# A change to a kernel

A Trainium2 kernel in raw Bass. Each change is traced through the code before it is run; then its result is given, and at the end why.

## The inputs

From the reference program:

~~~python
kernel_name = 'mk_gnn_resnorm_d2_gnn_r8_73b5a0'
~~~

The reference program's inputs, by name, type and shape:

~~~text
x: float32 [12500, 128]
src: int32 [200000]
dst: int32 [200000]
L0_gnn_W_heads: float32 [8, 128, 64]
L0_gnn_a_heads: float32 [8, 128]
L0_gnn_gamma_h: float32 [8, 64]
L0_gnn_beta_h: float32 [8, 64]
L0_gnn_W_out: float32 [512, 128]
L0_gnn_a_out: float32 [256]
L0_gnn_gamma_o: float32 [128]
L0_gnn_beta_o: float32 [128]
L0_gnn_W_res: float32 [128, 128]
L0_gnn_b_res: float32 [128]
L1_gnn_Wl0: float32 [128, 128]
L1_gnn_Wr0: float32 [128, 128]
L1_gnn_b0: float32 [128]
L1_gnn_g0: float32 [128]
L1_gnn_be0: float32 [128]
L1_gnn_rm0: float32 [128]
L1_gnn_rv0: float32 [128]
L1_gnn_Wl1: float32 [128, 128]
L1_gnn_Wr1: float32 [128, 128]
L1_gnn_b1: float32 [128]
L1_gnn_g1: float32 [128]
L1_gnn_be1: float32 [128]
L1_gnn_rm1: float32 [128]
L1_gnn_rv1: float32 [128]
~~~

## The kernel

This version passes the check below. Parts that the changes do not touch are left out, as marked.

~~~python
from contextlib import ExitStack
import numpy as np
import concourse.bass as bass
from concourse import mybir
F32 = mybir.dt.float32
I32 = mybir.dt.int32
I16 = mybir.dt.int16
BF16 = mybir.dt.bfloat16
ALU = mybir.AluOpType
ACT = mybir.ActivationFunctionType
AX = mybir.AxisListType.X
ds = bass.ds
# ... lines 13 to 15 left out
H = 8
DH = 64
NP_ = 125
NT = N // NP_
TC = 4
CH = TC * NP_
NC = N // CH
EP = 128
TH = 8
PAIRS = TH // 2
SB = -(-E // (2 * TH * EP))
# ... lines 27 to 31 left out
WIN = 22
# ... lines 33 to 41 left out
KB = 64
SLOTS = 32
GP = KB * SLOTS // EP
TP = 7
GT = GP + TP
LT_ = 18
# ... lines 48 to 54 left out
LV = 2 * GT + TP
# ... lines 56 to 66 left out
    def __init__(self, eng, sem, base=0):
        self.eng, self.sem, self.base, self.k = eng, sem, base, 0
# ... lines 69 to 129 left out
def gnn_kernel(nc, x, src_t, dst_t, dst, W_heads, a_heads, gamma_h, beta_h, W_out, a_out, gamma_o, beta_o,
               W_res, b_res, Wl0, Wr0, b0, g0, be0, rm0, rv0, Wl1, Wr1, b1, g1, be1, rm1, rv1, out):
    ctx = ExitStack()
    with ctx:
# ... lines 134 to 154 left out
        list_src = dram("list_src", (NT, GP * EP), BF16)
        list_dst = dram("list_dst", (NT, EP, GT), BF16)
# ... lines 157 to 180 left out
        oh = sb("oh", [EP, 2, TH, WIN])
# ... lines 182 to 266 left out
        table1 = den[0:NP_, 0:KB * D3 // 2].bitcast(BF16).rearrange("p (k n) -> p k n", k=KB)
# ... lines 268 to 272 left out
        before_j = sb("before_j", [128, LT_, LT_], BF16)
# ... lines 274 to 281 left out
        earlier = den[0:EP, 11400:11400 + ET // 2].bitcast(BF16)
        tile_max = part(acc, SB, 7424, 2 * TH)
        tile_lt = part(acc, SB, 10240, NT, 2 * TH)
        tile_n = part(acc, SB, 7460, NT)
        iota_p = stg[:, 0, 0:128]
        e_both = sb("e_both", [128, 2])
        broken = sb("broken", [128, 2])
        roff1 = sb("roff1", [128, 1])
        dst_off = sb("dst_off", [128, 1])
        gen_f = sb("gen_f", [1, 2])
        gen_i = sb("gen_i", [1, 2], I32)
        def carve(at):
            def take(p, dims, dt=F32):
                n = int(np.prod(dims))
                words = n if dt in (F32, I32) else -(-n // 2)
                v = acc[0:p, at[0]:at[0] + words]
                at[0] += words
                assert at[0] <= H * SW
                v = v if dt == F32 else v.bitcast(dt)
                names = "abc"[:len(dims)]
                v = v[:, 0:n]
                if len(dims) == 1:
                    return v
                return v.rearrange(f"p ({' '.join(names)}) -> p {' '.join(names)}", **dict(zip(names, dims)))
            return take
        take = carve([12544])
        le = take(128, (LT_, COLS), BF16)
        (e_rank, e_a, e_cum, e_u, e_w, e_t, e_g, e_p, e_cnt, e_most) = (take(128, (LT_,)) for _ in range(10))
        e_in, e_np = (take(128, (LT_,), BF16) for _ in range(2))
        e_vals = take(128, (LT_, 4), BF16)
# ... lines 312 to 318 stand in the diff
        e_rhs = take(128, (LT_, LV + 1), BF16)
        o_src = take(128, (GP,), BF16)
        o_src_t = take(GP, (EP,), BF16)
        o_dst = take(128, (GT + 1,), BF16)
        o_idf = take(128, (TP,))
        o_idx = take(128, (TP,), I32)
        rel_all = acc[0:EP, 17000:17000 + ET]
        cur_all = acc[0:EP, 18600:18600 + NPAIR]
        e_all = acc[0:128, 12544 + LT_ * COLS // 2:12544 + 4352]
        take = carve([12544])
        h_rows = take(128, (GP, D3), BF16)
        h_prow = [take(128, (TP, D3), BF16) for _ in range(2)]
        h_x, h_h, h_z = ([take(NP_, (D,)) for _ in range(2)] for _ in range(3))
        h_ag = take(NP_, (D,))
        h_aT, h_hT = take(128, (NP_,)), take(128, (NP_,))
        h_idx = [take(128, (TP,), I32) for _ in range(2)]
        h_dst = [take(128, (GT + 1,), BF16) for _ in range(2)]
        h_dstm = take(128, (GT + 1,), BF16)
        h_zp = [take(NP_, (D3,), BF16) for _ in range(2)]
        h_zr = take(NP_, (D,))
        z_parts = [rows_all[0:NP_, u * (TC * D3 // 2):(u + 1) * (TC * D3 // 2)].bitcast(BF16).rearrange("p (t n) -> p t n", t=TC)
                   for u in range(4)]
        def fin_parts(e, u, table):
            return table1[:, ds((e + u) * TC, TC), :] if table else z_parts[u % 4]
        z_rest = rows_all[0:NP_, 2 * TC * D3:2 * TC * D3 + TC * D].rearrange("p (t n) -> p t n", t=TC)
        oh_src = [rhs[0:NP_, :, :, :].rearrange("p a t n -> p (a t n)")[:, u * (EP * GP // 2):(u + 1) * (EP * GP // 2)]
                  .bitcast(BF16).rearrange("p (g s) -> p g s", g=GP) for u in range(2)]
        h_src = [rows_all[0:NP_, u * (EP * GP // 2):(u + 1) * (EP * GP // 2)].bitcast(BF16) for u in range(2)]
# ... lines 347 to 349 left out
        oh_dst1 = rows_all[:, 2 * TH * ROW0:2 * TH * ROW0 + (GT * NP_ + 1) // 2].bitcast(BF16)[:, 0:GT * NP_].rearrange("p (g n) -> p g n", g=GT)
        oh_dst = [stg[:, :, :].rearrange("p b n -> p (b n)").bitcast(BF16)[:, 0:GT * NP_].rearrange("p (g n) -> p g n", g=GT),
# ... lines 352 to 356 left out
        psa = psb("psa", [128, 4, 512])
# ... lines 358 to 360 left out
        p_src_t = psa[0:GP, 3, 128:192].bitcast(BF16)
# ... lines 362 to 366 left out
        alone = sem("alone")
# ... lines 368 to 390 left out
        adx_ready = sem("adx_ready")
        exp_arg = sem("exp_arg")
        wgt_ready = sem("wgt_ready")
        den_ps = sem("den_ps")
        rhs_ready = sem("rhs_ready")
        sums_ps = sem("sums_ps")
        sums_used = sem("sums_used")
        dve_w = sem("dve_w")
        dve_r = sem("dve_r")
        fl_ps = sem("fl_ps")
        fl_sb = sem("fl_sb")
        fl_out = [sem(f"fl_out{i}") for i in range(FB)]
        fl_free = sem("fl_free")
        den_clear = sem("den_clear")
        rng_done = sem("rng_done")
        def phase_sems(name, plain, primed=()):
            S = {k: sem(f"{name}_{k}") for k in tuple(plain) + tuple(primed)}
            S["primed"] = [S[k] for k in primed]
            return S
        n_x = phase_sems("n_x", ("in0", "in1", "in2", "in3", "xps", "row", "out0", "out1"), ("xsb", "mps", "msb", "stored"))
        n_bn = phase_sems("n_bn", ("in0", "in1", "bc"), ("row", "stat"))
        n_msg = phase_sems("n_msg", ("in0", "in1", "bc", "out0", "out1", "scored", "own"), ("nrm", "mps", "zt", "tps", "row", "stored"))
        den_sems = phase_sems("n_d", ("cp", "dif", "ex", "parts", "rs"), ("ps", "dn", "tps", "rt"))
        n_den = [dict(den_sems, turn=k + 1, base=k * NC) for k in range(2)]
        norm_plain = ("in0", "in1", "in2", "in3", "xps", "acp", "row", "out0", "out1",
                      "var", "std", "own_b")
        n_fin = phase_sems("n_f0", norm_plain, ("xsb", "mps", "msb", "stored"))
# ... lines 418 to 424 stand in the diff
        h_out = [sem(f"h_out{u}") for u in range(2)]
        act_l = sem("act_l")
        dup_l = sem("dup_l")
        block = ctx.enter_context(nc.Block())
        ENGINES = 5
        def phase_end(eng, k):
            eng.drain().then_inc(phase, 1)
            eng.wait_ge(phase, ENGINES * k)
        def node_ranges(eng, spec, run, after=None):
            def rounds(s0, v, lo, hi):
                of = gen_i[0:1, 0:1] if spec.get("rest") else lohi[0:1, ds(v + 2 * NS, 1)]
                longest = eng.value_load(of, min_val=1, max_val=N + WIN)
                with eng.Fori(0, longest, WIN) as w0:
                    run(s0, v, lo, hi, w0)
            if spec["parts"]:
                with eng.Fori(0, NS) as s:
                    lo = eng.value_load(lohi[0:1, ds(s + NS, 1)], min_val=0, max_val=2 * SB - RING)
                    hi = eng.value_load(lohi[0:1, ds(s, 1)], min_val=1, max_val=2 * SB - RING + 1)
                    rounds(s * SN, s, lo, hi)
                    if after:
                        after(s)
            elif spec.get("rest"):
                rounds(0, WHOLE, 0, eng.value_load(gen_i[0:1, 1:2], min_val=1, max_val=SB))
            else:
                rounds(0, WHOLE, 0, TRIPS)
        def halves(eng, spec, lo, hi, nxt, front, main):
            slots = spec["slots"]
# ... lines 452 to 468 left out
        MAX_ROUNDS = NS * (SN // WIN + 1) + 3 * (N // WIN + 2)
        MAX_BLOCKS = (SB + 1) * MAX_ROUNDS
        MAX_HALVES = 2 * MAX_BLOCKS
# ... lines 472 to 474 left out
        def value(eng, reg, most=MAX_HALVES):
            return eng.snap(reg, min_val=1, max_val=most)
# ... lines 477 to 482 left out
        def sums(half, q, h):
            return psa[:, q, 0:h * WIN] if h > 1 else psa[:, half, q * WIN:(q + 1) * WIN]
# ... lines 485 to 519 left out
        def lists_ps(v):
            return psa[:, 3, v * GT:min((v + 1) * GT, LV)]
        def pool_pass(eng, spec, ni, nk, fst):
            def run(s0, v, lo, hi, w0):
                eng.reg_mov(fst, 1)
                with eng.Fori(lo, hi, spec["step"]):
                    i = count(eng, ni, MAX_BLOCKS)
                    for slot in range(spec["slots"]):
# ... lines 528 to 530 left out
                        for j in range(slot * TH, slot * TH + TH):
                            if j % 2 == 0:
                                eng.wait_ge(sums_ps, k * PAIRS + (j % TH // 2 + 1))
                                eng.sem_inc(alone, 1)
# ... lines 535 to 541 left out
        def pool_step(eng, layer):
            n0 = NT * layer
            def gathers(e, k):
                u = k % 2
                eng.wait_ge(h_in["idx"][u], (e + n0) * 8 + 16 * (k // 2 + 1))
                if later(e, k):
                    eng.wait_ge(hyb["seg"], e + (n0 + k - 1))
                    eng.sem_inc(alone, 1)
# ... lines 550 to 565 left out
        def pool_fin(eng):
# ... lines 567 to 574 left out
            by_four_from_table(eng, KB // (4 * TC), store, stored)
        @block.gpsimd
        def _(eng):
# ... lines 578 to 607 left out
            eng.affine_select(out=before_j[:, :, :], in_=before_j[:, :, :], compare_op=ALU.is_gt, fill=0.0, base=0,
                              pattern=[[1, LT_], [-1, LT_]], channel_multiplier=0).then_inc(cst, 1)
# ... lines 610 to 627 left out
            eng.sem_inc(lst["read"], 1)
# ... lines 629 to 651 left out
        def sp_pass(eng, spec, regs, bases, lists=None):
# ... lines 653 to 655 left out
            def list_load(c):
                n = count(eng, lists, MAX_BLOCKS)
                at = eng.value_load(tstart[0:1, ds(c, 1)], min_val=0, max_val=ET - LT_)
                eng.wait_ge(lst["read"], n)
                eng.sem_inc(alone, 1)
                eng.dma_start(le, edges_d[:, ds(at, LT_), :]).then_inc(lst["in"], 16)
# ... lines 662 to 686 left out
            def run(s0, v, lo, hi, w0):
# ... lines 688 to 699 left out
                def main(b, slot, next_front):
                    if slot == 0:
                        count(eng, nb, MAX_BLOCKS)
# ... lines 703 to 709 left out
                    eng.wait_ge(rows_in[spec["name"]][slot], value(eng, nb) * (16 * TH))
# ... lines 711 to 728 left out
            for slot in range(spec["slots"]):
                eng.wait_ge(idx_in[slot], value(eng, ni) * 16)
            eng.sem_inc(alone, 1)
        def sp_step(eng, layer):
            n0 = NT * layer
            def lists(e, k):
# ... lines 735 to 737 left out
                eng.dma_start(h_src[u], list_src[ds(e + k, 1), :].to_broadcast([NP_, EP * GP])).then_inc(h_in["lists"][u], 16)
                if before:
                    eng.wait_ge(hyb["ohd"], n + (k - 1))
                eng.dma_start(h_dst[u][:, 0:GT], list_dst[ds(e + k, 1), :, :].rearrange("o p t -> p (o t)")
# ... lines 742 to 759 left out
        def sp_node(eng, S, first, second=None):
# ... lines 761 to 769 left out
        def _(eng):
# ... lines 771 to 789 left out
            load(a_bc[:, :, :], a_heads.rearrange("(o h) j -> o h j", o=1).to_broadcast([128, H, 2 * DH]))
# ... lines 791 to 805 left out
            load(basei, base_d.rearrange("(o v) q -> o (v q)", o=1).to_broadcast([EP, NV * NPAIR]))
# ... lines 807 to 820 left out
            load(ao_bc, a_out.rearrange("(o r j) -> o r j", o=1, r=2).to_broadcast([NP_, 2, D]))
# ... lines 822 to 841 left out
            for k, (Wl, Wr, vectors) in enumerate(((Wl0, Wr0, (b0, g0, be0, rm0, rv0)), (Wl1, Wr1, (b1, g1, be1, rm1, rv1)))):
                load(wl_s[:, k, :], Wl)
                load(wr_s[:, k, :], Wr)
                for i, vec in enumerate(vectors):
                    load(vrow[:, k, i, :], vec.rearrange("(o n) -> o n", o=1).to_broadcast([128, D]))
# ... lines 847 to 851 left out
            for layer, spec in enumerate((S0, S1)):
                for k in range(0, KB, KB // 4) if layer else ():
                    rows_k = t_parts[layer][AHEAD + k * NP_:AHEAD + (k + KB // 4) * NP_, :]
                    load(table1[:, k:k + KB // 4, :], rows_k.rearrange("(k p) n -> p k n", p=NP_))
                sp_pass(eng, spec, regs, bases)
                eng.wait_ge(sp_in, 16 * n_in[0])
                phase_end(eng, 9 + 2 * layer)
                by_step(eng, sp_step(eng, layer))
                phase_end(eng, 10 + 2 * layer)
        LOADS_1 = 16 * 11
        LOADS_T = 16 * 13
        LOADS_4 = LOADS_T + 32
        LOADS_7 = LOADS_4 + 16 * (2 + 14 + 1)
        def act_lists(eng, regs):
            nli, nst, nev, na, at = regs
            for r in (nli, nst, nev, na):
                eng.reg_mov(r, 0)
            def squares(first):
                n = count(eng, nli, MAX_BLOCKS) if first else value(eng, nli, MAX_BLOCKS)
                tiles = range(LT_ // 2) if first else range(LT_ // 2, LT_)
                link = DynLinks(eng, act_l, na)
                if first:
                    eng.wait_ge(lst["pos"], n)
                    eng.wait_ge(lst["sc"], n)
                for j in tiles:
                    last = eng.activation(e_pos[:, j, :], iota_p[:, :], ACT.Square, bias=e_p[:, j:j + 1])
                link(last)
                half = e_pos[:, tiles[0]:tiles[-1] + 1, :]
                link(eng.activation(half, half, ACT.Relu, bias=ones[:, 0:1], scale=-1.0))
# ... lines 881 to 896 stand in the diff
                eng.sem_inc(lst["ev"], 1)
                eng.dma_start(list_dst[ds(c, 1), :, :].rearrange("o p t -> p (o t)"), o_dst[:, 0:GT]).then_inc(lst["out"], 16)
            def store_idx(blk):
                n = count(eng, nst, MAX_BLOCKS)
                c = two_before(eng, at, blk)
                eng.wait_ge(lst["tp"], n)
                link = DynLinks(eng, act_l, na)
                link(eng.activation(o_src_t, p_src_t, ACT.Copy))
# ... lines 905 to 915 stand in the diff
                if h == 1:
                    eng.wait_ge(oh_ready, f)
                    eng.activation(ohb[:, half, :, :], oh[:, half, :, :], ACT.Copy).then_inc(ohb_ready, 1)
                eng.wait_ge(oht_ps, f)
                eng.activation(oht[:, :, :], p_oht[0:WIN, :, 0:EP], ACT.Copy).then_inc(oht_sb, 1)
            def main(b, slot, next_front):
                half, blk = slot % 2, block_of(spec, b, slot)
                m = count(eng, nm, MAX_HALVES)
                eng.wait_ge(exp_arg, m)
                eng.activation(wgt[:, half, :, 0:h], s_d[:, :, 0:h], ACT.Exp).then_inc(wgt_ready, 1)
                next_front()
                if lists and half == 0:
# ... lines 928 to 934 stand in the diff
                for i in range(NCHUNK):
                    u = i % FB
                    eng.wait_ge(fl_ps, s * NCHUNK + (i + 1))
                    eng.wait_ge(fl_free, s * NCHUNK + (i + 1))
                    eng.activation(stg[:, u, :], psa[:, u, 0:CH], ACT.Copy).then_inc(fl_sb, 1)
            node_ranges(eng, spec, lambda s0, v, lo, hi, w0: halves(eng, spec, lo, hi, nxt, front, main), after)
            if lists:
                for b in range(SB, NT + 2):
# ... lines 943 to 950 stand in the diff
                eng.wait_ge(lst["out"], value(eng, lists[2], MAX_BLOCKS) * 48 + 48)
                eng.sem_inc(alone, 1)
        def act_clear(eng, h):
            eng.activation(den[0:h, 0:NW], zeros[0:h, 0:1].to_broadcast([h, NW]), ACT.Copy).then_inc(den_clear, 1)
        def act_den(eng, S, h):
            def copy(e, u):
                eng.wait_ge(S["ps"], e + (S["base"] + u + 1))
                eng.activation(dslot[0:h, u, :], den[0:h, ds((e + u) * CH, CH)], ACT.Copy).then_inc(S["cp"], 1)
            by_chunk(eng, copy)
        def act_reciprocals(eng, S, h):
            eng.wait_ge(S["dif"], S["turn"])
            eng.activation(rest[:, 0:NT * h], rest[:, 0:NT * h], ACT.Exp, scale=-1.0).then_inc(S["ex"], 1)
            eng.wait_ge(S["parts"], S["turn"])
            def chunk_parts(e, u):
                eng.wait_ge(S["tps"], e + (S["base"] + u + 1))
                eng.activation(rslot[:, u, :, 0:3 * h], rparts[:, ds((e + u) * TC, TC), 0:3 * h],
                               ACT.Copy).then_inc(S["rs"], 1)
            def turned(e, u):
                eng.wait_ge(S["tps"], e + (S["base"] + u + 3))
                eng.activation(recT[0:3 * h, ds((e + u) * CH, CH)].rearrange("p (t n) -> p t n", t=TC),
                               p_turn[u][0:3 * h, 0:TC, 0:NP_], ACT.Copy).then_inc(S["rt"], 1)
            by_chunk(eng, chunk_parts, turned)
        def act_node(eng, S):
            def copies(e, u):
                eng.wait_ge(S["xps"], e + (u + 1))
                eng.wait_ge(S["mps"], e + (u + 1))
                eng.activation(xT[:, u % 2, :], psc[:, u % 2, 0:CH], ACT.Copy).then_inc(S["xsb"], 1)
# ... lines 978 to 988 left out
            by_lagged_pairs(eng, KB // (4 * TC), round_)
        def act_step(eng, layer):
            n0 = NT * layer
            def own_copy(e, k):
                eng.wait_ge(hyb["turn"], e + (n0 + k + 3))
                eng.wait_ge(hyb["mps"], e + (n0 + k + 2))
                eng.activation(h_hT, psc[:, 1, 2 * D:2 * D + NP_], ACT.Copy).then_inc(hyb["ht"], 1)
            def evict(e, k, g):
                eng.wait_ge(hyb["gps"], (e + n0) * GP + (k * GP + g + 1))
                eng.activation(h_rows[:, g, :], psa[:, g % 4, 0:D3], ACT.Copy).then_inc(hyb["ev"], 1)
# ... lines 999 to 1011 left out
            def step(e, t):
                gather, node = there(e, t), there(e, t - 2)
                for g in range(GP):
                    if gather:
                        evict(e, t, g)
                    if node and g == 7:
                        own_copy(e, t - 2)
                    if node and layer and g == GP - 1:
# ... lines 1020 to 1027 left out
        def _(eng):
# ... lines 1029 to 1033 left out
            eng.activation(identb[:, :], ident[:, :], ACT.Copy)
            eng.activation(selb[:, :, :], sel[:, :, :], ACT.Copy)
            eng.activation(onesb[:, :], ones[0:3, 0:128], ACT.Copy)
            eng.activation(upb[:, :], up[:, :], ACT.Copy)
            phase_end(eng, 1)
            S = n_x
            def copy_x(e, u):
                eng.wait_ge(S["mps"], e + (u + 1))
                eng.wait_ge(S["xps"], e + (u + 1))
                eng.activation(xT[:, u % 2, :], psc[:, u % 2, 0:CH], ACT.Copy).then_inc(S["xsb"], 1)
# ... lines 1044 to 1053 left out
            def add_bias(e, u):
                eng.wait_ge(S["mps"], e + (u + 3))
                eng.wait_ge(S["tps"], e + (u + 1))
                eng.activation(mT[u], psa[0:D, u, 0:CH], ACT.Identity, bias=bcol[:, 0:1]).then_inc(S["zt"], 1)
            def copy_rows(e, u):
                eng.wait_ge(S["tps"], e + (u + 3))
                eng.wait_ge(S["stored"], e + (u + 1))
                eng.activation(rowb[:, u, :, 0:D], psa[0:NP_, 2 + u, 0:TC * D].rearrange("p (t n) -> p t n", t=TC),
                               ACT.Copy).then_inc(S["row"], 1)
# ... lines 1063 to 1081 left out
        def pe_pass(eng, spec, regs, lists=None):
# ... lines 1083 to 1085 left out
            def turn_sources():
                n = value(eng, lists, MAX_BLOCKS)
                eng.wait_ge(lst["ev"], n)
                eng.wait_ge(lst["ix"], n)
                eng.transpose(p_src_t, o_src, identb[:, :]).then_inc(lst["tp"], 1)
            def bucket_counts():
                n = count(eng, lists, MAX_BLOCKS)
                eng.wait_ge(lst["oh"], n)
                for j in range(LT_):
                    last = eng.matmul(psa[:, 2, 0:KB], upb[:, :], e_oh[:, j, :], start=(j == 0), stop=(j == LT_ - 1))
                last.then_inc(lst["lt"], 1)
            def rest_counts():
                n = value(eng, lists, MAX_BLOCKS)
                eng.wait_ge(lst["nps"], n)
                eng.matmul(psa[:, 2, KB:KB + 1], up[:, :], e_nps, start=True, stop=True).then_inc(lst["lt2"], 1)
            def scatter(n):
                eng.wait_ge(lst["ohp"], n)
                eng.wait_ge(lst["rhs"], n)
                for j in range(LT_):
                    last = eng.matmul(psa[:, 3, 0:LV], e_pos[:, j, :], e_rhs[:, j, 0:LV], start=(j == 0), stop=(j == LT_ - 1))
                last.then_inc(lst["sc"], 1)
            def front(b, slot, first):
# ... lines 1108 to 1111 left out
                eng.wait_ge(ohb_ready, value(eng, nf))
# ... lines 1113 to 1117 left out
            def scores(half):
                f = value(eng, nf)
                eng.wait_ge(oht_sb, f)
                count(eng, nwins[half], MAX_HALVES)
                eng.wait_ge(adw_in[half], value(eng, nwins[half]) * (16 * PAIRS))
# ... lines 1123 to 1127 left out
            def main(b, slot, next_front):
                half = slot % 2
                if slot == 0:
                    count(eng, nb, MAX_BLOCKS)
# ... lines 1132 to 1135 left out
                else:
                    eng.wait_ge(oh_ready, value(eng, nf))
                    eng.wait_ge(rows_in[spec["name"]][slot], value(eng, nb) * (16 * TH))
                if spec["count"]:
                    for j in range(TH):
                        last = eng.matmul(p_dens[half][0:hd, (j // 2) * WIN:(j // 2 + 1) * WIN], wgt[:, half, j, 0:hd],
                                          oh[:, half, j, :], start=(j % 2 == 0), stop=(j % 2 == 1))
                    last.then_inc(den_ps, 1)
                next_front()
                for q in range(PAIRS):
# ... lines 1146 to 1150 left out
                    for j in (2 * q, 2 * q + 1):
                        right = rhs[:, half, j, 0:h * WIN] if spec["weighted"] else oh[:, half, j, :]
# ... lines 1153 to 1158 left out
                if lists and half == 1:
                    rest_counts()
                    scatter(value(eng, lists, MAX_BLOCKS))
            def after(s):
                eng.wait_ge(rng_done, s + 1)
                for i in range(NCHUNK):
                    p, ck, u = i % HP, i // HP, i % FB
                    eng.wait_ge(fl_sb, s * NCHUNK + (i + 1))
                    for r in range(2):
                        last = eng.matmul(psa[r * DH:(r + 1) * DH, u, 0:CH], wz[:, 2 * p + r, :],
# ... lines 1169 to 1181 left out
            for c in TAIL_LISTS if lists else ():
# ... lines 1183 to 1185 left out
                scatter(value(eng, lists, MAX_BLOCKS))
            if lists:
                eng.reg_add(lists, lists, 1)
                turn_sources()
                scatter(value(eng, lists, MAX_BLOCKS))
                eng.reg_add(lists, lists, 1)
                turn_sources()
        def pe_step(eng, layer):
# ... lines 1194 to 1211 left out
            def gather(e, k, g):
# ... lines 1213 to 1215 left out
                if g >= 4 or there(e, k - 1):
                    eng.wait_ge(hyb["ev"], n * GP + (k * GP + g - 3))
                for q in range(4):
                    last = eng.matmul(psa[q * SLOTS:(q + 1) * SLOTS, g % 4, 0:D3],
# ... lines 1220 to 1222 left out
            def segment(e, k, g):
                u, n = k % 2, e + n0
                if g == 0:
                    eng.wait_ge(hyb["ohd"], n + (k + 1))
                    if later(e, k):
                        eng.wait_ge(hyb["comb"], n + (k - 1))
                        eng.sem_inc(alone, 1)
                if g < GP:
                    eng.wait_ge(hyb["ev"], n * GP + (k * GP + g + 1))
                if g == GP:
                    eng.wait_ge(h_in["rows"][u], n * (8 * TP) + 16 * TP * (k // 2 + 1))
                rows_g = h_rows[:, g, :] if g < GP else h_prow[u][:, g - GP, :]
                last = eng.matmul(psc[0:NP_, 2 + u, 0:D3], oh_dst[u][:, g, :], rows_g, start=(g == 0), stop=(g == GT - 1))
                if g == GT - 1:
                    last.then_inc(hyb["seg"], 1)
            def step(e, t):
                for first in range(0, GP, 4):
# ... lines 1240 to 1247 left out
                for g in range(GP, GT) if there(e, t - 1) else ():
# ... lines 1249 to 1255 left out
        def pe_den(eng, S, h):
            def turn(e, u):
                eng.wait_ge(S["dn"], e + (S["base"] + u + 1))
                eng.wait_ge(S["cp"], e + (S["base"] + u + 1))
                eng.sem_inc(alone, 1)
                for t in range(TC):
                    last = eng.transpose(psa[0:NP_, u, t * h:(t + 1) * h], dslot[0:h, u, t * NP_:(t + 1) * NP_],
# ... lines 1263 to 1265 left out
        def pe_reciprocals(eng, S, h):
# ... lines 1267 to 1274 left out
            eng.sem_inc(alone, 1)
# ... lines 1276 to 1283 left out
        def pe_node(eng, S, tile, loads, weights):
            turn = pe_transpose(eng, S, tile, loads)
            def products(e, u):
                eng.wait_ge(S["xsb"], e + (u + 3))
                eng.wait_ge(S["zt"], e + (NC + u + 1))
                eng.matmul(psa[0:D, u % 2, 0:CH], weights, xT[:, u % 2, :], start=True, stop=True).then_inc(S["mps"], 1)
            def turn_back(e, u):
                eng.wait_ge(S["zt"], e + (NC + u + 3))
                eng.wait_ge(S["msb"], e + (u + 3))
                for t in range(TC):
                    last = eng.transpose(psa[0:NP_, 2 + u % 2, t * D:(t + 1) * D], mT[u % 2][:, t * NP_:(t + 1) * NP_], ident[:, :])
# ... lines 1295 to 1302 left out
            by_lagged_pairs(eng, KB // (4 * TC), round_)
        @block.tensor
        def _(eng):
# ... lines 1306 to 1319 left out
            def node_scores(e, u):
                eng.wait_ge(S["msb"], e + (u + 3))
                eng.wait_ge(S["xsb"], e + (u + 3))
                for t in range(TC):
                    last = eng.matmul(psa[0:NP_, u % 2, t * 2 * H:(t + 1) * 2 * H], xT[:, u % 2, t * NP_:(t + 1) * NP_],
# ... lines 1325 to 1340 left out
            def spread_heads(e, u):
                eng.wait_ge(n_bn["row"], e + (u + 1))
                spread_chunk((psa, psc)[u], e, u).then_inc(n_bn["bc"], 1)
# ... lines 1344 to 1353 left out
            def messages(e, u):
                eng.wait_ge(S["nrm"], e + (u + 3))
                eng.wait_ge(S["zt"], e + (u + 1))
                for p in range(HP):
                    last = eng.matmul(psa[0:D, u, 0:CH], wob[:, p, :], y1[:, u, p, :], start=(p == 0), stop=(p == HP - 1))
                last.then_inc(S["mps"], 1)
            def turn_messages(e, u):
                eng.wait_ge(S["zt"], e + (u + 3))
                eng.wait_ge(S["row"], e + (u + 1))
                for t in range(TC):
                    last = eng.transpose(psa[0:NP_, 2 + u, t * D:(t + 1) * D], mT[u][:, t * NP_:(t + 1) * NP_], ident[:, :])
# ... lines 1365 to 1370 left out
            eng.matmul(psa[:, 3, 0:LV], zeros[:, :], ones[:, 0:LV], start=True, stop=True).then_inc(lst["sc"], 1)
# ... lines 1372 to 1377 left out
            def spread_row(e, u):
                eng.wait_ge(n_bn["row"], e + (NC + u + 1))
                eng.matmul(psa[:, u, 0:CH], onesb[:, :], recT[0:3, ds((e + u) * CH, CH)],
                           start=True, stop=True).then_inc(n_bn["bc"], 1)
            by_chunk(eng, spread_row)
            phase_end(eng, 7)
            pe_node(eng, n_fin, xt, 1, w_a[:, :])
            phase_end(eng, 8)
            for layer, spec in enumerate((S0, S1)):
                pe_pass(eng, spec, regs)
                phase_end(eng, 9 + 2 * layer)
                by_step(eng, pe_step(eng, layer))
                phase_end(eng, 10 + 2 * layer)
        def dve_pass(eng, spec, regs, bases, lists=None):
            nb, nf, nm, nk, nxt, nl = regs
            eng.reg_mov(nb, 0)
            h, acc_v, weighted, hd = spec["heads"], acc_view(spec), spec["weighted"], spec.get("dens")
            def per_edge(v, n):
                return v.unsqueeze(2).to_broadcast([EP, LT_, n])
            def buckets(c, meanwhile):
                n = count(eng, lists, MAX_BLOCKS)
                link = DynLinks(eng, dve_w, nl)
                tt = eng.tensor_tensor
                eng.wait_ge(lst["in"], n * 16)
                link(tt(e_in, le[:, :, 5], chunk_no[:, ds(c, 1)].to_broadcast([EP, LT_]), ALU.is_equal))
                link(tt(e_vals, le[:, :, 0:4], per_edge(e_in, 4), ALU.mult))
                tt(e_oh, iota1[:, 0:KB].unsqueeze(1).to_broadcast([EP, LT_, KB]), per_edge(e_vals[:, :, 2], KB),
                   ALU.is_equal).then_inc(lst["oh"], 1)
                meanwhile()
                link(tt(e_cnt, e_cnt, e_in, ALU.add))
                link.end()
            def ranks(meanwhile):
# ... lines 1410 to 1417 stand in the diff
                link(tt(e_rank, e_rank, le[:, :, 4], ALU.add))
                eng.sem_inc(lst["read"], 1)
                link(stt(e_a, e_rank, SLOTS - 0.5, e_vals[:, :, 3], ALU.is_lt, ALU.mult))
                link(tt(e_np, e_in, e_a, ALU.subtract))
                link(eng.tensor_reduce(e_nps, e_np, axis=AX, op=ALU.add))
                eng.sem_inc(lst["nps"], 1)
                link(tt(e_cum2, e_np.unsqueeze(1).to_broadcast([EP, LT_, LT_]), before_j[:, :, :], ALU.mult))
                link(eng.tensor_reduce(e_cum, e_cum2, axis=AX, op=ALU.add))
                link(stt(e_u, e_vals[:, :, 2], float(SLOTS), e_rank, ALU.mult, ALU.add))
                link(stt(e_u, e_u, MID - SLOTS, e_a, ALU.add, ALU.mult))
                link.end()
            def places():
                n = value(eng, lists, MAX_BLOCKS)
                link = DynLinks(eng, dve_w, nl)
                ts, tt, stt = eng.tensor_scalar, eng.tensor_tensor, eng.scalar_tensor_tensor
                eng.wait_ge(lst["lt2"], n)
                link(tt(e_cum, e_cum, psa[:, 2, KB:KB + 1].to_broadcast([EP, LT_]), ALU.add))
                link(stt(e_w, e_cum, GP * EP + MID, e_np, ALU.add, ALU.mult))
                link(tt(e_u, e_u, e_w, ALU.add))
                link(ts(e_t, e_u, 1.0 / EP, ROUND, ALU.mult, ALU.add))
                link(ts(e_g, e_t, 1.0 - ROUND, None, ALU.add))
                eng.wait_ge(lst["ohp"], n)
                link(stt(e_p, e_g, float(EP), e_u, ALU.mult, ALU.subtract))
                eng.sem_inc(lst["pos"], 1)
                link(tt(e_most, e_most, e_w, ALU.max))
                link.end()
# ... lines 1444 to 1453 stand in the diff
            def entries():
                n = value(eng, lists, MAX_BLOCKS)
                link = DynLinks(eng, dve_w, nl)
                tt = eng.tensor_tensor
                link(tt(e_ohg, iota1[:, 0:GT].unsqueeze(1).to_broadcast([EP, LT_, GT]), per_edge(e_g, GT), ALU.is_equal))
                eng.wait_ge(lst["sc"], n)
                eng.sem_inc(alone, 1)
                link(tt(e_rhs[:, :, 0:2 * GT].rearrange("p t (v g) -> p t v g", v=2),
                        e_ohg.unsqueeze(2).to_broadcast([EP, LT_, 2, GT]),
                        e_vals[:, :, 0:2].unsqueeze(3).to_broadcast([EP, LT_, 2, GT]), ALU.mult))
                link(tt(e_rhs[:, :, 2 * GT:LV], e_ohg[:, :, GP:GT], per_edge(e_vals[:, :, 2], TP), ALU.mult))
                eng.sem_inc(lst["rhs"], 1)
                link.end()
            basef_v = basef[:, :, :].rearrange("p v q -> p (v q)")
            def pairs(ap):
                return ap.rearrange("p (q i) -> p q i", i=2)
            def run(s0, v, lo, hi, w0):
                def base_at(b, slot):
                    return ds(v * NPAIR + pair_at(spec, b, slot), PAIRS)
                def front(b, slot, first):
                    half = slot % 2
                    f = count(eng, nf, MAX_HALVES)
                    if lists:
                        eng.tensor_tensor(oh[:, half, :, :], iota_w[:, :].unsqueeze(1).to_broadcast([EP, TH, WIN]),
                                          rel_all[:, ds(tile_at(spec, b, slot), TH)].unsqueeze(2).to_broadcast([EP, TH, WIN]),
                                          ALU.is_equal).then_inc(oh_ready, 1)
                        return
# ... lines 1481 to 1485 left out
                    link(eng.tensor_tensor(pairs(rel[:, :]), pairs(dstf[:, ds(tile_at(spec, b, slot), TH)]),
                                           cur[:, :].unsqueeze(2).to_broadcast([EP, PAIRS, 2]), ALU.subtract))
                    if h > 1:
                        eng.tensor_tensor(ohb[:, half, :, :], iota_w[:, :].unsqueeze(1).to_broadcast([EP, TH, WIN]),
                                          rel[:, :].unsqueeze(2).to_broadcast([EP, TH, WIN]),
                                          ALU.is_equal).then_inc(ohb_ready, 1)
                    eng.tensor_tensor(oh[:, half, :, :], iota_w[:, :].unsqueeze(1).to_broadcast([EP, TH, WIN]),
                                      rel[:, :].unsqueeze(2).to_broadcast([EP, TH, WIN]),
                                      ALU.is_equal).then_inc(oh_ready, 1)
                    link.end()
                def main(b, slot, next_front):
                    half = slot % 2
                    if slot == 0:
                        count(eng, nb, MAX_BLOCKS)
                    m = count(eng, nm, MAX_HALVES)
                    if weighted:
                        link = DynLinks(eng, dve_w, nl)
                        eng.wait_ge(adx_ready, value(eng, nf) + 2)
                        eng.wait_ge(rows_in[spec["name"]][slot], value(eng, nb) * (16 * TH))
# ... lines 1505 to 1509 left out
                        link(eng.tensor_tensor(m_, l_, pen[:, :].unsqueeze(2).to_broadcast([EP, TH, h]), ALU.add))
# ... lines 1511 to 1518 left out
                    if spec["count"]:
                        eng.wait_ge(den_ps, m)
                        eng.sem_inc(alone, 1)
                    next_front()
                    def weighted_onehots(q):
# ... lines 1524 to 1526 left out
                        eng.tensor_tensor(rhs[:, half, two, 0:h * WIN].rearrange("p t (h j) -> p t h j", h=h),
                                          oh[:, half, two, :].unsqueeze(2).to_broadcast([EP, 2, h, WIN]),
                                          wgt[:, half, two, 0:h].unsqueeze(3).to_broadcast([EP, 2, h, WIN]),
                                          ALU.mult).then_inc(rhs_ready, 1)
                    def weighted_onehot_half():
                        eng.wait_ge(wgt_ready, m)
                        eng.tensor_tensor(rhs[:, half, :, 0:WIN], oh[:, half, :, :], wgt[:, half, :, 0:1].to_broadcast([EP, TH, WIN]),
# ... lines 1534 to 1592 left out
                if lists:
                    link = DynLinks(eng, dve_w, nl)
                    eng.wait_ge(adx_ready, value(eng, nf) + 2)
                    link(eng.tensor_scalar(cur_all, basef[:, WHOLE, :], roff[:, 0:1], s1col[:, 0:1], ALU.add, ALU.min))
                    link(eng.tensor_tensor(pairs(rel_all), pairs(dstf[:, :]), cur_all.unsqueeze(2).to_broadcast([EP, NPAIR, 2]),
# ... lines 1598 to 1602 left out
                link(eng.tensor_scalar(roff[:, :], roff[:, :], float(WIN), None, ALU.add))
                link.end()
            def after(s):
                link = Links(eng, dve_r, s * (NCHUNK + 3))
                link(eng.tensor_scalar(s1col[:, :], s1col[:, :], float(SN), None, ALU.add))
# ... lines 1608 to 1615 left out
                eng.sem_inc(alone, 1)
# ... lines 1617 to 1631 left out
        def dve_step(eng, nl, layer):
            tt, stt = eng.tensor_tensor, eng.scalar_tensor_tensor
            n0 = NT * layer
            def sources(e, k):
                u, n = k % 2, e + n0
                eng.wait_ge(h_in["lists"][u], n * 16 + 32 * (k // 2 + 1))
                if later(e, k):
                    eng.wait_ge(hyb["gps"], n * GP + (k - 1) * GP)
                    eng.sem_inc(alone, 1)
                eng.tensor_scalar(oh_src[u].rearrange("p g s -> p (g s)"), h_src[u], node1[:, 0:1], None,
                                  ALU.is_equal).then_inc(hyb["ohs"], 1)
            def targets(e, k):
# ... lines 1644 to 1646 left out
                link(tt(h_dstm[:, 0:GT], h_dst[u][:, 0:GT], dst_off[:, 0:1].to_broadcast([EP, GT]), ALU.add))
                if later(e, k):
                    eng.wait_ge(hyb["seg"], n + (k - 1))
                    eng.sem_inc(alone, 1)
                link(tt(oh_dst[u], iota1[:, 0:NP_].unsqueeze(1).to_broadcast([EP, GT, NP_]),
                        h_dstm[:, 0:GT].unsqueeze(2).to_broadcast([EP, GT, NP_]), ALU.is_equal))
# ... lines 1653 to 1669 left out
            def centre(e, k):
# ... lines 1671 to 1675 left out
                link(tt(z, psc[0:NP_, 1, 0:D], rcnt[:, ds(e + k, 1)].to_broadcast([NP_, D]), ALU.mult))
                link(tt(z, z, psc[0:NP_, 1, D:2 * D], ALU.add))
                if layer:
# ... lines 1679 to 1681 left out
                    eng.sem_inc(alone, 1)
# ... lines 1683 to 1720 left out
        def _(eng):
# ... lines 1722 to 1735 left out
            def window_rows(h):
                sc, k = nsc[:, :, h:2 * h], 2 * h + 1
                link(tt(nlr[:, :, 0:h], sc, amax[0:NP_, 0:h].unsqueeze(1).to_broadcast([NP_, NT, h]), ALU.add))
                link(eng.scalar_tensor_tensor(nwin[:, :, h:2 * h], nlr[:, :, 0:h], SLOPE, nlr[:, :, 0:h], ALU.mult, ALU.max))
                link(eng.tensor_copy(nwin[:, :, 0:h], sc))
# ... lines 1741 to 1749 left out
            def clear_sums(columns, k=None):
                link(eng.memset(acc[:, 0:columns], 0.0))
                if k:
                    eng.wait_ge(den_clear, k)
                    eng.sem_inc(alone, 1)
# ... lines 1755 to 1761 left out
            for v in range(NV):
                s0, s1 = (0, N) if v == WHOLE else (v * SN, (v + 1) * SN)
                link(ts(tb_b[:, v, :], gmin[:, :], float(s0), float(s1), ALU.max, ALU.min))
                link(ts(tb_r[:, v, :], tb_b[:, v, :], float(-s0), None, ALU.add))
                link(ts(tb_e[:, v, :], gmax[:, :], float(s1 - 1), None, ALU.min))
# ... lines 1767 to 1773 left out
            link(tt(tile_lt, tile_max.unsqueeze(1).to_broadcast([SB, NT, 2 * TH]),
                    chunk_no[0:SB, :].unsqueeze(2).to_broadcast([SB, NT, 2 * TH]), ALU.is_lt))
# ... lines 1776 to 1778 left out
            for s in range(NS):
                link(ts(tch[:, 0, :], bmn[:, 1, :], float(s * SN), None, ALU.is_ge))
                link(ts(tch[:, 1, :], bmn[:, 0, :], float((s + 1) * SN), None, ALU.is_lt))
# ... lines 1782 to 1789 left out
            link(ts(tstart[:, :], p_dens[1][0:1, 0:NT], float(ET - LT_), None, ALU.min))
# ... lines 1791 to 1796 left out
            link(ts(lo, lo, -1.0, float(2 * SB), ALU.mult, ALU.add))
            link(ts(lo, lo, float(2 * SB - 1), None, ALU.min))
# ... lines 1799 to 1803 left out
            link(ts(last_lo, n_trips, float(-RING), float(2 * SB), ALU.mult, ALU.add))
            link(tt(lo, lo, last_lo, ALU.min))
            link(eng.scalar_tensor_tensor(hi, n_trips, float(RING), lo, ALU.mult, ALU.add))
            link(ts(hi, hi, float(1 - RING), None, ALU.add))
# ... lines 1808 to 1814 left out
            for q, nodes, first in ((src_q, srci, 1.0), (dst_q, dstf[:, :], 0.0)):
                link(ts(q, nodes, float(-(NP_ // 2)), 1.0 / NP_, ALU.add, ALU.mult))
# ... lines 1817 to 1820 left out
            link(ts(edges_b[:, :, 3], src_q, KB + 0.5, None, ALU.is_lt))
            link(eng.memset(edge_keys, -1.0))
            link(eng.scalar_tensor_tensor(edge_keys[:, NC + 1:NC + 1 + ET], dst_q, 101.0, src_q, ALU.mult, ALU.add))
            for col, q, nodes, back in ((1, src_q, srci, NP_ + 1.0), (0, dst_q, dstf[:, :], 1.0)):
                link(eng.scalar_tensor_tensor(q, q, float(-NP_), nodes, ALU.mult, ALU.add))
# ... lines 1826 to 1828 left out
            link(eng.memset(s1col[:, :], float(SN)))
# ... lines 1830 to 1834 left out
            def score_rows(e, u):
# ... lines 1836 to 1839 left out
                sc = psa[0:NP_, u % 2, 0:TC * 2 * H].rearrange("p (t k) -> p t k", t=TC)
                eng.tensor_copy(rowb[:, u % 2, :, D:D + H], sc[:, :, 0:H]).then_inc(S["row"], 1)
                eng.tensor_copy(nsc[:, ds((e + u) * TC, TC), :], sc).then_inc(S["msb"], 1)
# ... lines 1843 to 1856 left out
            def denominators(S, h):
                def keep(e, u):
                    eng.wait_ge(S["ps"], e + (S["base"] + u + 3))
                    ts(dnode[:, ds((e + u) * (TC * h), TC * h)], psa[0:NP_, u, 0:TC * h], 1.0, None,
# ... lines 1861 to 1863 left out
                eng.sem_inc(alone, 1)
            def reciprocals(S, h, loads, dnode):
# ... lines 1866 to 1868 left out
                link(tt(by_node(rest), by_node(bnode), amax[0:NP_, 0:h].unsqueeze(1).to_broadcast([NP_, NT, h]),
# ... lines 1870 to 1886 left out
            def normalise_heads(e, u):
# ... lines 1888 to 1891 left out
                tt(yv, yv, (psa, psc)[u][:, :, 0:CH], ALU.mult).then_inc(S["row"], 1)
# ... lines 1893 to 1925 left out
            def row_scores(e, u):
# ... lines 1927 to 1929 left out
                for r in range(2):
                    last = tt(a_prod[r], z, ao_bc[:, r, :].unsqueeze(1).to_broadcast([NP_, TC, D]), ALU.mult)
# ... lines 1932 to 1949 left out
            link(eng.memset(s1col[:, :], float(N)))
# ... lines 1951 to 1954 left out
            eng.sem_inc(lst["pos"], 1)
# ... lines 1956 to 1959 left out
            link(ts(e_both[:, 1:2], e_both[:, 1:2], GT * EP - 0.25 + MID, None, ALU.is_gt))
# ... lines 1961 to 1966 left out
            link(ts(broken[:, 0:1], psc[:, 3, 0:1], float(E), None, ALU.is_equal))
# ... lines 1968 to 1973 left out
            link(eng.memset(gen_f[:, 1:2], float(SB - 1)))
            link(tt(gen_f[:, :], gen_f[:, :], broken[0:1, 0:1].to_broadcast([1, 2]), ALU.mult))
# ... lines 1976 to 1979 left out
            def normalise(e, u):
# ... lines 1981 to 1983 left out
                tt(cols, cols, psa[:, u, 0:CH], ALU.mult).then_inc(S["row"], 1)
# ... lines 1985 to 1993 left out
            def product(bank):
                return psa[0:NP_, bank, 0:TC * D].rearrange("p (t n) -> p t n", t=TC)
            def layer_norm(S):
                def residual(e, u):
# ... lines 1998 to 2000 left out
                    eng.sem_inc(alone, 1)
                    tt(mT[u % 2], aT[:, u % 2, :], psa[0:D, u % 2, 0:CH], ALU.add).then_inc(S["zt"], 1)
                def centre(e, u):
# ... lines 2004 to 2012 left out
                    eng.sem_inc(alone, 1)
# ... lines 2014 to 2043 left out
                by_lagged_pairs(eng, KB // (4 * TC), round_)
# ... lines 2045 to 2092 left out
~~~

## The check

Each version is built for the chip and then run in the instruction-level simulator with its race detector on. The run must end, and the outputs must be finite and agree with the reference within bounds. A version can fail by a data race, a semaphore race, a deadlock, NaN or inf, wrong values, a read of memory that it has not written, or a refusal by the build. The simulator fills memory that was never written with NaN and refuses most reads of bytes that still belong to an earlier tile.

## Change 1, to the kernel above

~~~diff
--- before.py
+++ after.py
@@ -312,7 +312,6 @@
         e_nps = take(128, (1,))
         e_oh = take(128, (LT_, KB), BF16)
         e_prod = take(128, (LT_, KB), BF16)
-        e_lt = take(128, (KB,), BF16)
         e_cum2 = take(128, (LT_, LT_), BF16)
         e_pos = take(128, (LT_, EP), BF16)
         e_ohg = take(128, (LT_, GT), BF16)
@@ -418,7 +417,7 @@
         for k in ("zt", "tps"):
             n_fin[k] = n_msg[k]
         n_fin["own_a"] = n_msg["own"]
-        lst = phase_sems("ls", ("in", "read", "oh", "lt", "lts", "nps", "lt2", "pos", "ohp", "rhs", "sc", "ev", "tp", "ix", "out"))
+        lst = phase_sems("ls", ("in", "read", "oh", "lt", "nps", "lt2", "pos", "ohp", "rhs", "sc", "ev", "tp", "ix", "out"))
         hyb = phase_sems("h", ("ohs", "ohd", "gps", "ev", "seg", "comb", "var", "std", "norm", "own"),
                          ("turn", "at", "ht", "mps", "used"))
         h_in = {k: [sem(f"h_{k}_in{u}") for u in range(2)] for k in ("lists", "idx", "own", "rows")}
@@ -881,16 +880,12 @@
                 link.end()
                 if not first:
                     eng.sem_inc(lst["ohp"], 1)
-            def counted(n):
-                eng.wait_ge(lst["lt"], n)
-                eng.activation(e_lt, psa[:, 2, 0:KB], ACT.Copy).then_inc(lst["lts"], 1)
             def evict(blk):
                 n = count(eng, nev, MAX_BLOCKS)
                 c = two_before(eng, at, blk)
                 link = DynLinks(eng, act_l, na)
                 eng.wait_ge(lst["sc"], n)
                 eng.wait_ge(lst["out"], n * 48)
-                eng.activation(o_idf, lists_ps(2), ACT.Copy)
                 eng.activation(o_src, lists_ps(1)[:, 0:GP], ACT.Copy)
                 link(eng.activation(o_dst[:, 0:GT], lists_ps(0), ACT.Copy))
                 link.end()
@@ -905,11 +900,11 @@
                 link.end()
                 eng.dma_start(list_src[ds(c, 1), :].rearrange("o (g p) -> (o g) p", p=EP), o_src_t).then_inc(lst["out"], 16)
                 eng.dma_start(list_idx[ds(c, 1), :, :].rearrange("o p t -> p (o t)"), o_idx).then_inc(lst["out"], 16)
-            return squares, evict, store_idx, counted
+            return squares, evict, store_idx
         def act_pass(eng, spec, nf, nm, nxt, lists=None):
             h = spec["heads"]
             if lists:
-                squares, evict, store_idx, counted = act_lists(eng, lists)
+                squares, evict, store_idx = act_lists(eng, lists)
             def front(b, slot, first):
                 half = slot % 2
                 f = count(eng, nf, MAX_HALVES)
@@ -928,7 +923,6 @@
                     evict(blk)
                     squares(True)
                 if lists and half == 1:
-                    counted(value(eng, lists[0], MAX_BLOCKS))
                     store_idx(blk)
                     squares(False)
             def after(s):
@@ -943,8 +937,6 @@
                     evict(b)
                     if b <= NT:
                         squares(True)
-                    if b < NT:
-                        counted(value(eng, lists[0], MAX_BLOCKS))
                     store_idx(b)
                     if b <= NT:
                         squares(False)
@@ -1410,8 +1402,9 @@
                 n = value(eng, lists, MAX_BLOCKS)
                 link = DynLinks(eng, dve_w, nl)
                 tt, stt = eng.tensor_tensor, eng.scalar_tensor_tensor
-                eng.wait_ge(lst["lts"], n)
-                link(tt(e_prod, e_oh, e_lt.unsqueeze(1).to_broadcast([EP, LT_, KB]), ALU.mult))
+                eng.wait_ge(lst["lt"], n)
+                eng.sem_inc(alone, 1)
+                link(tt(e_prod, e_oh, psa[:, 2, 0:KB].unsqueeze(1).to_broadcast([EP, LT_, KB]), ALU.mult))
                 ins = eng.tensor_reduce(e_rank, e_prod, axis=AX, op=ALU.add)
                 meanwhile()
                 link(ins)
@@ -1444,10 +1437,11 @@
             def index_list():
                 n = value(eng, lists, MAX_BLOCKS)
                 link = DynLinks(eng, dve_w, nl)
-                eng.wait_ge(lst["ev"], n)
+                eng.wait_ge(lst["sc"], n)
                 eng.wait_ge(lst["out"], n * 48)
                 eng.sem_inc(alone, 1)
-                link(eng.scalar_tensor_tensor(o_idf, o_idf, float(NP_), lists_ps(1)[:, GP:GT], ALU.mult, ALU.add))
+                link(eng.tensor_scalar(o_idf, lists_ps(2), float(NP_), None, ALU.mult))
+                link(eng.tensor_tensor(o_idf, o_idf, lists_ps(1)[:, GP:GT], ALU.add))
                 link(eng.tensor_scalar(o_idx, o_idf, float(AHEAD), float(AHEAD + N - 1), ALU.max, ALU.min))
                 eng.sem_inc(lst["ix"], 1)
                 link.end()
~~~

### Trace

1. The hunks, in order.
- Carve: `e_lt` (KB=64 BF16, 32 words) goes; `e_cum2`, `e_pos`, `e_ohg`, `e_rhs`, `o_*` move down 32 words.
- `lst`: `lts` goes.
- ACT `counted` goes, with its `lt` wait, `lts` increment and read of `psa[:, 2, 0:KB]`. ACT `evict` loses the copy `lists_ps(2)` -> `o_idf`.
- `act_lists` returns three functions. The calls of `counted` in main and in the tail go.
- DVE `ranks`: waits `lt`, adds a `sem_inc(alone)`, reads bank 2 of `psa` directly.
- DVE `index_list`: waits `sc` instead of `ev`, and builds `o_idf` from bank 3 with two instructions instead of one.

2. Space and addresses. GP = 64*32/128 = 16, GT = 23, LV = 53. If COLS is 6 (its line is left out), `le` takes 54 words and the ten `e_*` 180. The two small BF16 tiles take 18, `e_vals` 36, `e_nps` 1, `e_oh` and `e_prod` 576 each: 1441. Then `e_cum2` 162, `e_pos` 1152, `e_ohg` 207, `e_rhs` 486, `o_src` 8, `o_src_t` 64, `o_dst` 12, `o_idf` and `o_idx` 14: 3546, formerly 3578. `e_all` ends at 4352 words past 12544, so all moved tiles stay inside it, and `rel_all` at 17000 is clear. Each start is a whole word, so BF16 and FP32 alignment holds.

3. Names. `lts` and `e_lt` have two users each in the printed code: `counted` and `ranks`. Both changed. `lst` had no primed names and `lts` was not among the visible single increments (`read`, `pos`, `sc`). A use in an omitted line cannot be seen.

4. Operands. `tt(e_prod, e_oh, psa[:, 2, 0:KB]...)` has one SBUF and one PSUM tensor. `tensor_scalar(o_idf, lists_ps(2), ...)` has one PSUM input. `tensor_tensor(o_idf, o_idf, lists_ps(1)[:, GP:GT])` has one of each. VectorE may take one PSUM tensor, as the Trainium skill's PSUM page states. Shapes: `lists_ps(2)` is columns 46 to 53, 7 = TP; `lists_ps(1)[:, 16:23]` is 7; `o_idf` is 7. All outputs are in SBUF.

5. Values. Formerly the count was rounded to BF16 and multiplied by 0 or 1. Now the FP32 count times 0 or 1 is rounded on the write of the BF16 `e_prod`. The result is the same number even above 256. `o_idf` was q*125 + remainder in FP32 and still is, with integers far below 2^24. No value moves.

6. Does bank 2 stay safe? Round n: DVE increments `oh` to n, PE runs `bucket_counts` and its last matmul increments `lt` to n, DVE reads after `eng.wait_ge(lst["lt"], n)`. PE next writes bank 2 in `rest_counts`, behind `wait_ge(lst["nps"], n)`; that increment follows the linked product and several linked reductions, so the read is over. Then DVE reads column KB in `places` behind `lt2`. `bucket_counts` for n+1 waits for `oh` n+1, which the DVE issues after `places` n in the visible data flow. ACT no longer touches the bank. Closed by the `nps` wait.

7. Which orders did `counted` carry besides? DVE overwrites `e_oh` in round n+1: the matmuls of round n have read it once `lt` is n, now waited directly. ACT writes `e_pos` behind `pos` and `sc`, not behind `lt`. `o_src` is rewritten in `evict` n+1 after `store_idx` n waited for `tp` n, so PE has read it. Nothing visible hung on the ACT wait for `lt`.

8. Is `sc` >= n the right value for `index_list`? The opening `eng.matmul(psa[:, 3, 0:LV], zeros...)` increments `sc` to 1, and scatter n takes it to n+1. `evict` of round n also waits for `sc` n. For n=1 the DVE reads the zeros just written, not unwritten PSUM. For n=2 it reads scatter 1, and in the middle scatter n-1. In the last round, b = NT+1, the old `ev` n itself required `sc` n, so the new wait can be met whenever the old one could. No deadlock: every DVE wait became an ancestor of the former one.

9. Can PE overwrite bank 3 under the DVE? In round n the next PE write is `turn_sources`, behind both `ev` n and `ix` n. `ix` comes after the linked reads. Scatter n additionally waits for `ohp` n, which ACT gives after `store_idx` n and thus after `tp` n. The transpose at columns 128:192 of the preceding round came before scatter n-1, hence before `sc` n. PE against both readers is closed by the `ix` and `ev` waits.

10. Can ACT and DVE now read bank 3 together? ACT `evict` reads `lists_ps(1)[:, 0:GP]` and `lists_ps(0)` after `sc` n; DVE reads `lists_ps(2)` and `lists_ps(1)[:, GP:GT]` after the same `sc` n. Nothing orders the two, where `ev` did before. The bytes are disjoint (ACT 0:39, DVE 39:53) and both only read. The Trainium skill's PSUM page counts reads by two engines on one bank and quadrant as a collision on silicon, so on the chip this is a real hazard. Whether the simulator's detector reports a pair of reads is not shown; a race proper needs a writer, and there is none here. This stays open as the main risk.

11. `o_idf` and `o_idx`. ACT no longer writes `o_idf`, so all accesses are the DVE's, with `link` between the two new steps and the clamp. `o_idx` is overwritten behind `out` n*48, three DMAs of 16 each per round, unchanged; ACT sends it after `tp` n, which follows `ix` n.

12. Links. `index_list` now makes three linked steps instead of two. `DynLinks` is left out; `link.end()` takes no count from the caller, and blocks of differing lengths already share `nl`. The added `sem_inc(alone, 1)` feeds no printed wait. In `ranks` the product is linked before the reduction reads `e_prod`.

13. Weighing. Data flow, values, space and liveness all come out whole. The riskiest new access is the DVE read of bank 3 beside ACT's `evict`; against the writer it is closed by `eng.wait_ge(lst["ix"], n)` in `turn_sources`, against the other reader only by both being reads of disjoint columns. The forecast is a pass, with a bank conflict as the likeliest failure.

Verdict before the run: it passes the check (chance of passing: 66 in 100).

### Result

The version failed with a data race.

~~~text
PsumBankConflict: PSUM bank conflict (core 0): DVE READ(psa) and the earlier Activation READ(psa) both use PSUM bank 3, partitions 0-31, and nothing orders them: the earlier instruction is Activation instruction #670 and engine DVE is only synchronized with Activation instructions through #666.
Prior Instruction I-3879 : ACT Activation out=[dt.bfloat16@acc_set+32128:[[40352, 128], [1, 23]]] in=[dt.float32@psa_set+1536:[[2048, 128], [1, 23]], 0, 1, 0] func=ActivationFunctionType.Copy  update:S[act_l]++1
Current Instruction I-11671 : DVE TensorScalarPtr out=[dt.float32@acc_set+16076:[[20176, 128], [1, 7]]] in=[dt.float32@psa_set+1582:[[2048, 128], [1, 7]], 125] op0=AluOpType.mult reverse0=False op1=AluOpType.bypass reverse1=False apply_transpose=False is_tensor_scalar_addr=False is_scalar_tensor_tensor=False is_tensor_tensor_scan=False negate_second_output=False  update:S[dve_w]++1
~~~

## Trying a fix

Step 10 names this fault. In bank 3, ACT #670 reads 23 columns at psa 1536, `lists_ps(0)` into `o_dst`, and the DVE reads 7 at 1582, `lists_ps(2)`. Both wait only for `sc`. The `index_list` wait must again be `ev`, given after `evict`.

~~~diff
--- before.py
+++ after.py
@@ -1438,5 +1438,5 @@
                 n = value(eng, lists, MAX_BLOCKS)
                 link = DynLinks(eng, dve_w, nl)
-                eng.wait_ge(lst["sc"], n)
+                eng.wait_ge(lst["ev"], n)
                 eng.wait_ge(lst["out"], n * 48)
                 eng.sem_inc(alone, 1)
~~~

`evict` gives `ev` only after `link.end()`, so both ACT reads are over before the DVE touches bank 3. `ix` then holds back `turn_sources` and, through the next `sc`, the next `evict`. The wait is the original one, so it adds no cycle; the removed copy and `counted` stay removed. What remains is a fault hidden so far, most likely in the direct bank 2 read of `ranks` or in left-out code. Chance of passing: 88 in 100.

The patched version passed the check.

The run confirms that the `ev` wait closes the reported conflict; the patched version was not run on a chip. It cures the fault. It gives up the overlap between `evict` and `index_list`, and keeps the dropped copies and both direct DVE reads. The cause's "Both wait only for `sc`" is false: both also wait for `out` at `n * 48`, which does not order them either. The place of `turn_sources` in the main loop of the PE is left out, so the path through the next `sc` is not printed in full; the printed `store_idx`, which waits for `tp` and stands before the next `evict`, gives the same order.

## Why change 1 failed

The Trainium skill's PSUM page gives the deciding rule, and the message bears it out: two engines may not use one bank and quadrant unordered, reads against reads included. Before the change, the DVE's wait for `ev` protected these lines, because ACT's `evict` increments it after its reads.

A chip would be harmed when the reads overlap: that page reports `PSUM_COLLISION` and wrong data for ScalarE and VectorE reads, even at disjoint columns. No run shows this kernel on a chip.

The trace in hindsight. Step 10 found the exact pair and then let it go: "a race proper needs a writer, and there is none here." That was assumed. The same step had already cited the PSUM page's rule. The statement of the check does not name PSUM bank conflicts; the run shows that the detector reports such a pair of reads. With that rule and no order between the two engines, a failure was the better forecast.

Step 13 repeated the error by closing the reader pair with "both being reads of disjoint columns". Disjoint columns do not separate accesses to one bank and quadrant.

Step 8 checked the replaced wait for the data it lets through and for reachability. That `ev` had also ordered ACT's bank-3 reads was noted in step 10, and there it was not counted as decisive. The space total of step 2, recounted with its assumed COLS of 6, stands at 3546 words against 3578. The bank-2 read of step 6 remains in the patched version, which passed.

To carry over. When a wait on another engine's completion is replaced by a wait on an earlier common event, compare every PSUM bank and quadrant that both engines touch afterwards. Two unordered reads at disjoint columns already count as a conflict.
